# A change to a kernel

A Trainium2 kernel in raw Bass. Each change is traced through the code before it is run; then its result is given, and at the end why.

## The kernel

This version passes the check below. Parts that the changes do not touch are left out, as marked.

~~~python
from contextlib import ExitStack
import concourse.bass as bass
from concourse import mybir
P = 128
F32 = mybir.dt.float32
I32 = mybir.dt.int32
ALU = mybir.AluOpType
ACT = mybir.ActivationFunctionType
AX_X = mybir.AxisListType.X
GROUP = 4
GROUPS = 4
RING = GROUP * GROUPS
MIN_SLOTS = 20
TOP = 8
END_PARTS = ((0, 2), (2, 1), (3, 1))
OWN_SLOTS = 5
DICE_EPS = 0.001
BN_EPS = 1e-05
CHUNK = 256
FILLERS = (10, 5)
def recommender_kernel(nc, items, users, history, item_table, user_table, W1, b1, g1, be1, a1,
                       W2, b2, g2, be2, a2, W3, b3, out):
    B, HIST = history.shape
    N_ITEM, D = item_table.shape
    N_USER = user_table.shape[0]
    D_IN, D1 = W1.shape
    D2 = W2.shape[1]
    TILES = B // P
    KX, M1, M2 = D_IN // P, D1 // P, D2 // P
    spans = [(0, P), (P, P)] + [(b, CHUNK) for b in range(CHUNK, B, CHUNK)]
    N_SPANS = len(spans)
    NARROW = 2
    DIRECT = 4
    QUARTER = 4 * P
    Z_DVE = 2
    FIRST = 2 * P
    EARLY = 8
    LOW, HIGH = HIST // 2, HIST - MIN_SLOTS
    BINS = HIGH - LOW + 1
    LAST, LAST_ITEM = N_USER - 1, N_ITEM - 1
    SLOTS = TILES * HIST
    COLS = SLOTS + HIST + 2 * RING
    PAIRS = SLOTS // GROUP + TILES + 1
    assert D == P and D_IN == 3 * P and B % CHUNK == 0 and TILES * P == B
    assert CHUNK == 2 * P and N_USER % 2 == 0 and BINS * TILES <= 512 and 2 * TILES * TILES <= 512
    with ExitStack() as ctx:
        def sb(name, shape, dt=F32):
            return ctx.enter_context(nc.sbuf_tensor(name, shape, dt))
        def sem(name):
            return ctx.enter_context(nc.semaphore(name))
        h1 = sb("h1", [P, M1, B])
        w1 = sb("w1", [P, KX, D1])
        w2 = sb("w2", [P, M1, D2])
        wide = sb("wide", [P, 4 * B])
        work = sb("work", [P, 3 * M1 * CHUNK])
        WHOSE, OUT = HIST, HIST + 2
        ROW = HIST + 4
        people = wide[:, 0:TILES * ROW].rearrange("p (t x) -> p t x", x=ROW)
        at = TILES * ROW
        own_rows = [wide[:, at + i * TILES * D:at + (i + 1) * TILES * D].rearrange("p (s d) -> p s d", d=D) for i in range(2)]
        at += 2 * TILES * D
        slot_no = wide[:, at:at + COLS]
        at += COLS
        own_places = [room.rearrange("p (s b) -> p s b", b=P)
                      for room in (wide[:, at:at + OWN_SLOTS * P], work[:, 3 * M1 * CHUNK - OWN_SLOTS * P:3 * M1 * CHUNK])]
        assert at + OWN_SLOTS * P <= 4 * B
        n_idx = TILES * HIST
        assert 2 * M1 == TILES
        places = h1[:, :, B - 2 * P:B].rearrange("p m (j b) -> p m j b", b=P)
        assert n_idx <= B - 2 * P
        hist_raw = h1[:, 0, 0:n_idx].bitcast(I32)
        hist_fix = h1[:, 1, 0:n_idx]
        is_last = h1[:, 2, 0:n_idx]
        hist_low = h1[:, 3, 0:n_idx]
        bin_ranks = h1[:, 4, 0:BINS * TILES]
        slot_part = h1[:, 5, 0:TILES * TILES]
        reached = h1[:, 6, 0:BINS * TILES]
        stream = work[:, 0:COLS].bitcast(I32)
        raw = work[:, COLS:COLS + GROUP * PAIRS]
        score = work[:, COLS + GROUP * PAIRS:COLS + 2 * GROUP * PAIRS]
        assert COLS + 2 * GROUP * PAIRS <= 3 * M1 * CHUNK
        h2 = wide[:, 0:M2 * B].rearrange("p (m b) -> p m b", m=M2)
        dev = [work[:, i * M1 * CHUNK:(i + 1) * M1 * CHUNK] for i in range(3)]
        gate = h1.rearrange("p m b -> p (m b)")[:, 0:TILES * D2].rearrange("p (t f) -> p t f", f=D2)
        zw = h1.rearrange("p m b -> p (m b)")[:, TILES * D2:2 * TILES * D2].rearrange("p (m b) -> p m b", m=M2)
        assert 2 * TILES * D2 <= M1 * B
        back = w1.rearrange("p k n -> p (k n)")[:, 4 * CHUNK:4 * CHUNK + TILES * P].rearrange("p (t b) -> p t b", b=P)
        assert 4 * CHUNK + TILES * P <= KX * D1
        col_tree = w1.rearrange("p k n -> p (k n)")[:, 0:4 * CHUNK]
        ids_raw = sb("ids_raw", [P, 2 * TILES], I32)
        ids_fix = sb("ids_fix", [P, 2 * TILES])
        ids_far = sb("ids_far", [P, 2 * TILES])
        ids_upto = sb("ids_upto", [P, 2 * TILES])
        goes_on = sb("goes_on", [P, 2 * TILES])
        own_sum = sb("own_sum", [P, 2 * TILES])
        own_idx = sb("own_idx", [P, 2 * TILES], I32)
        next_row = sb("next_row", [P, 2, D])
        next_idx = sb("next_idx", [P, 2], I32)
        lasts_row = sb("lasts_row", [P, TILES])
        rank_row = sb("rank_row", [P, TILES])
        rank_sb = sb("rank_sb", [P, TILES])
        more_places = [sb(f"more_places{i}", [P, P]) for i in range(2)]
        own_rank = sb("own_rank", [P, 2, TILES])
        most_f = sb("most_f", [1, 2])
        more = sb("more", [1, 2], I32)
        half_no = sb("half_no", [P, 1])
        last_no = sb("last_no", [P, 1])
        bin_no = sb("bin_no", [P, BINS])
        col_no = sb("col_no", [P, P])
        tile_floor = sb("tile_floor", [P, TILES])
        not_after = sb("not_after", [P, TILES, TILES])
        not_before = sb("not_before", [P, P])
        bin_rows = sb("bin_rows", [P, BINS])
        bin_ends = sb("bin_ends", [P, BINS])
        bin_base = sb("bin_base", [P, BINS])
        whose = sb("whose", [P, TILES, 2])
        fewest = sb("fewest", [P, TILES])
        fewest_no = sb("fewest_no", [P, TILES])
        left = sb("left", [P, TILES])
        slots = sb("slots", [P, TILES])
        tile_slots = sb("tile_slots", [P, TILES], I32)
        ends_f = sb("ends_f", [P, TILES + 1])
        ends = sb("ends", [P, TILES + 1], I32)
        top = sb("top", [P, TOP])
        slot_idx = sb("slot_idx", [P, RING], I32)
        rows = sb("rows", [P, RING, D])
        dev_sq = rows.rearrange("p j d -> p (j d)")
        assert RING * D >= M1 * CHUNK
        prod = sb("prod", [P, GROUP, D])
        scaled = sb("scaled", [P, GROUP, D])
        ranked = sb("ranked", [P, 2, ROW])
        own = sb("own", [P, 2, D])
        last_row = sb("last_row", [P, D])
        last_item = sb("last_item", [P, D])
        last_prod = sb("last_prod", [P, D])
        last_score = sb("last_score", [P, 1])
        last_weight = sb("last_weight", [P, 1])
        last_scaled = sb("last_scaled", [P, D])
        both_T = sb("both_T", [P, 2 * P])
        pooled_T = sb("pooled_T", [P, P])
        ident = sb("ident", [P, P])
        mean_of1 = sb("mean_of1", [P, P])
        ones = sb("ones", [P, P])
        n_par = 3 * M1 + 4 * M2
        par_rows = sb("par_rows", [n_par, P])
        par = sb("par", [P, n_par])
        alphas = sb("alphas", [P, 2])
        rest = sb("rest", [P, 2])
        over = sb("over", [P, 2])
        bias3 = sb("bias3", [P, 1])
        stats1 = sb("stats1", [P, M1, TILES, 6])
        stats2 = sb("stats2", [P, M2, N_SPANS - 1, 6])
        mv = sb("mv", [P, M1, 2])
        mv_end = sb("mv_end", [P, M1, 2])
        bn_v = sb("bn_v", [P, M1])
        bn_s = sb("bn_s", [P, M1])
        bn_r = sb("bn_r", [P, M1])
        bn_m = sb("bn_m", [P, M1])
        scale1 = sb("scale1", [P, M1])
        shift1 = sb("shift1", [P, M1])
        scale2 = sb("scale2", [P, M2])
        shift2 = sb("shift2", [P, M2])
        col_sum = sb("col_sum", [P, CHUNK])
        sq_sum = sb("sq_sum", [P, CHUNK])
        var_eps = sb("var_eps", [P, 1])
        root = [sb(f"root{i}", [P, CHUNK]) for i in range(2)]
        stats3 = sb("stats3", [P, TILES, 6])
        mv3 = sb("mv3", [P, TILES, 2])
        var2 = sb("var2", [P, TILES])
        root2 = sb("root2", [P, TILES])
        inv2 = sb("inv2", [P, TILES])
        guess = sb("guess", [P, TILES - EARLY])
        minus_arg = sb("minus_arg", [P, TILES])
        y_sum = sb("y_sum", [P, TILES])
        root_dry = sb("root_dry", [P, 1])
        at_place = sb("at_place", [P, TILES, TILES])
        y_placed = sb("y_placed", [P, TILES, TILES])
        y_out = sb("y_out", [P, TILES])
        b1c, g1c, be1c = (par[:, i * M1:(i + 1) * M1] for i in range(3))
        b2c, g2c, be2c, w3c = (par[:, 3 * M1 + i * M2:3 * M1 + (i + 1) * M2] for i in range(4))
        ps = ctx.enter_context(nc.psum_tensor("ps", [P, 8, 512], F32))
        most_ps = ps[0:1, 0, 0:2 * P].rearrange("p (i b) -> p i b", b=P)
        bins_ps = ps[:, 2, 0:BINS]
        before_ps = ps[:, 2, 64:64 + BINS]
        ids_neg = ps[:, 1, 0:2 * TILES]
        ids_slot = ps[:, 1, 32:32 + 2 * TILES]
        ids_in = ps[:, 1, 64:64 + 2 * TILES]
        lasts = ps[:, 1, 96:96 + TILES]
        lasts_cut = ps[:, 1, 112:112 + TILES]
        rank = ps[:, 0, 2 * P:2 * P + TILES]
        rank_bins = ps[:, 1, 144:144 + TILES]
        same = ps[:, 1, 256:512].rearrange("p (t u) -> p t u", u=TILES)
        own_slots = [ps[:, 3, i * TILES * TILES:(i + 1) * TILES * TILES].rearrange("p (s t) -> p s t", t=TILES) for i in range(2)]
        hist_sign = [ps[:, 4 + 2 * i:6 + 2 * i, :].rearrange("p a f -> p (a f)")[:, 0:n_idx // 2] for i in range(2)]
        in_bin = ps[:, 4, 0:BINS * TILES].rearrange("p (c t) -> p c t", t=TILES)
        rows_ps = ps[:, 6, 0:ROW]
        own_ps = ps[:, 7, 0:2 * D]
        filler_ps = ps[:, 7, 3 * P:4 * P]
        par_ps = ps[:, 2, 256:256 + n_par]
        pooled_ps = ps[:, 1, 0:P]
        l1_ps = ps[:, 2:4, :].rearrange("p a (m b) -> p (a m) b", b=P)
        user_now = ps[:, 4, 0:D]
        turn_ps = ps[:, 5, 0:2 * P]
        l2_ps = [ps[:, 2 * i:2 * i + 2, :].rearrange("p a (m b) -> p (a m) b", b=CHUNK) for i in range(2)]
        idle_ps = ps[:, 0, 0:P]
        avg_ps = [ps[:, 4 + 3 * i, 0:CHUNK] for i in range(2)]
        inv_ps = [ps[:, 5, i * CHUNK:(i + 1) * CHUNK] for i in range(2)]
        var_ps = ps[:, 6, 0:CHUNK]
        counted_ps = [ps[:, i, :] for i in range(3)]
        turned_ps = [ps[:, 3 + i, :] for i in range(2)]
        y_ps = ps[:, 0, 0:TILES]
        weighted_ps = [ps[:, 5 + i, :] for i in range(3)]
        ids_loaded = sem("ids_loaded")
        hist_loaded = [sem(f"hist_loaded{i}") for i in range(2)]
        par_loaded = sem("par_loaded")
        alphas_loaded = sem("alphas_loaded")
        last_loaded = sem("last_loaded")
        w1_loaded = sem("w1_loaded")
        w2_loaded = sem("w2_loaded")
        consts_made = sem("consts_made")
        prep = sem("prep")
        slots_counted = sem("slots_counted")
        most_turned = sem("most_turned")
        most_ready = sem("most_ready")
        own_found = sem("own_found")
        next_found = [sem(f"next_found{i}") for i in range(2)]
        own_moved = [sem(f"own_moved{i}") for i in range(2)]
        own_landed = [sem(f"own_landed{i}") for i in range(2)]
        own_ranked = sem("own_ranked")
        dried = sem("dried")
        signs_made = sem("signs_made")
        hist_fixed = sem("hist_fixed")
        keys_low = sem("keys_low")
        keys_fixed = sem("keys_fixed")
        flags_set = sem("flags_set")
        bins_counted = sem("bins_counted")
        bins_summed = sem("bins_summed")
        places_found = sem("places_found")
        more_found = [sem(f"more_found{i}") for i in range(2)]
        more_used = [sem(f"more_used{i}") for i in range(2)]
        own_places_found = [sem(f"own_places_found{i}") for i in range(2)]
        whose_kept = sem("whose_kept")
        plan_ready = sem("plan_ready")
        par_turned = sem("par_turned")
        par_ready = sem("par_ready")
        own_placed = [sem(f"own_placed{i}") for i in range(2)]
        rows_placed = sem("rows_placed")
        tile_kept = sem("tile_kept")
        slot_no_made = sem("slot_no_made")
        turned = sem("turned")
        both_kept = sem("both_kept")
        top_found = sem("top_found")
        keys_cut = sem("keys_cut")
        sorted_out = sem("sorted_out")
        idx_ready = sem("idx_ready")
        landed = [sem(f"landed{j}") for j in range(RING)]
        arrived = sem("arrived")
        stream_over = sem("stream_over")
        user_set = sem("user_set")
        item_set = sem("item_set")
        user_kept = sem("user_kept")
        last_dotted = sem("last_dotted")
        last_weighed = sem("last_weighed")
        last_ready = sem("last_ready")
        multiplied = sem("multiplied")
        dotted = sem("dotted")
        scored = sem("scored")
        slot_scaled = sem("slot_scaled")
        rows_free = sem("rows_free")
        end_scaled = sem("end_scaled")
        end_multiplied = sem("end_multiplied")
        end_dotted = sem("end_dotted")
        end_scored = sem("end_scored")
        slot_summed = sem("slot_summed")
        pooled = sem("pooled")
        pooled_kept = sem("pooled_kept")
        l1_done = sem("l1_done")
        l1_kept = sem("l1_kept")
        stats_done = sem("stats_done")
        passed = sem("passed")
        aggregated = [sem(f"aggregated{n}") for n in (1, 2)]
        bn_rooted = [sem(f"bn_rooted{n}") for n in (1, 2)]
        bn_step = [sem(f"bn_step{n}") for n in (1, 2)]
        bn_ready = [sem(f"bn_ready{n}") for n in (1, 2)]
        normed_act = sem("normed_act")
        normed_other = sem("normed_other")
        normed_first = sem("normed_first")
        col_step = sem("col_step")
        col_summed = sem("col_summed")
        avg_ready = sem("avg_ready")
        dev_ready = sem("dev_ready")
        squared = sem("squared")
        sq_step = sem("sq_step")
        sq_summed = sem("sq_summed")
        var_ready = sem("var_ready")
        rooted = sem("rooted")
        inverted = sem("inverted")
        arg_ready = sem("arg_ready")
        gated = sem("gated")
        dice_done = sem("dice_done")
        l2_done = sem("l2_done")
        l2_kept = sem("l2_kept")
        l2_stats_done = sem("l2_stats_done")
        z_normed = sem("z_normed")
        z_first = sem("z_first")
        z_turned = sem("z_turned")
        z_weighted = sem("z_weighted")
        z_for_count = sem("z_for_count")
        z_counted = sem("z_counted")
        zw_pool = sem("zw_pool")
        guessed = sem("guessed")
        var2_ready = sem("var2_ready")
        rooted2 = sem("rooted2")
        inv2_step = sem("inv2_step")
        arg2_ready = sem("arg2_ready")
        gated2 = sem("gated2")
        y_summed = sem("y_summed")
        backs_made = sem("backs_made")
        y_moved = sem("y_moved")
        y_home = sem("y_home")
        y_kept = sem("y_kept")
        stored = sem("stored")
        N_CONSTS = 16
        N_FIRST, N_IDENT = 3, 5
        def hold(eng, semaphore, value):
            if not isinstance(value, int):
                eng.wait_ge(semaphore, value)
                eng.sem_inc(passed, 1)
            elif value > 0:
                eng.wait_ge(semaphore, value)
        def end_of(eng, t):
            return eng.value_load(ends[0:1, t + 1:t + 2], min_val=MIN_SLOTS * (t + 1), max_val=HIST * (t + 1))
        def more_of(eng, i):
            return eng.value_load(more[0:1, i:i + 1], min_val=1, max_val=TILES - OWN_SLOTS)
        def chunk(c):
            return slice(spans[c][0], spans[c][0] + spans[c][1])
        def tiles_of(c):
            return range(spans[c][0] // P, (spans[c][0] + spans[c][1]) // P)
        def dev_of(c):
            return dev[c % 3][:, 0:M1 * spans[c][1]]
        def by_block(flat, m):
            return flat.rearrange("p (m b) -> p m b", m=m)
        def stats_of(c):
            return () if c == 0 else (0, slice(0, CHUNK)) if c == 1 else (c - 1, chunk(c))
        def by_other(c):
            return range(3, M1) if c == 0 else range(0, M1) if c in (2, 4) else range(5, M1) if c == 3 else range(M1 - 2, M1)
        def others(c):
            return sum(len(by_other(x)) for x in range(1, c + 1))
# ... lines 349 to 373 left out
        def _(pool):
# ... lines 375 to 385 left out
            nc.gpsimd.memset(ones[:, :], 1.0).then_inc(consts_made, 1)
            nc.gpsimd.iota(bin_no[:, :], [[1, BINS]], base=LOW, channel_multiplier=0,
                           allow_small_or_imprecise_dtypes=True).then_inc(consts_made, 1)
            nc.gpsimd.memset(not_before[:, :], -1.0).then_inc(consts_made, 1)
# ... lines 390 to 405 left out
            def gather_own(i, of, idx):
                nc.gpsimd.indirect_dma_start(of, None, (user_table, item_table)[i],
                                             bass.IndirectOffsetOnAxis(idx, 0)).then_inc(own_landed[i], 16)
# ... lines 409 to 413 left out
            for i in range(2):
                with pool.Fori(0, more_of(pool, i)) as s:
                    hold(pool, own_moved[i], s + 1)
                    nc.gpsimd.tensor_copy(next_idx[:, i:i + 1], own_idx[:, bass.ds(s + (i * TILES + OWN_SLOTS), 1)]).then_inc(next_found[i], 1)
                    hold(pool, next_found[i], s + 1)
                    gather_own(i, next_row[:, i, :], next_idx[:, i:i + 1])
            def gather(q, j):
                s = q * GROUP + j
                nc.gpsimd.indirect_dma_start(rows[:, s, :], None, user_table,
                                             bass.IndirectOffsetOnAxis(slot_idx[:, s:s + 1], 0)).then_inc(landed[s], 16)
            def relay(q, count):
                for j in range(GROUP):
                    pool.wait_ge(landed[q * GROUP + j], count)
                    pool.sem_inc(arrived, 1)
# ... lines 428 to 435 left out
            assert RING == 16
            with pool.Fori(1, rings) as r:
                for q in range(GROUPS):
                    hold(pool, idx_ready, GROUPS * r + (q + 1))
# ... lines 440 to 450 left out
            def normalise(c):
                for k in by_other(c):
                    nc.gpsimd.tensor_scalar(h1[:, k, chunk(c)], h1[:, k, chunk(c)], scale1[:, k:k + 1],
                                            shift1[:, k:k + 1], ALU.mult, ALU.add).then_inc(normed_other, 1)
# ... lines 455 to 477 left out
        def _(dve):
# ... lines 479 to 497 left out
            def find_own(i, c, n, at):
                square = [P, TILES, TILES]
                nc.vector.tensor_tensor(own_slots[i], ids_slot[:, c].unsqueeze(1).to_broadcast(square),
                                        col_no[:, 0:TILES].unsqueeze(2).to_broadcast(square), ALU.is_equal).then_inc(prep, 1)
                dve.wait_ge(prep, at + 1)
                by_slot = slot_part.rearrange("p (s t) -> p s t", t=TILES)
                nc.vector.tensor_tensor(by_slot, own_slots[i], ids_fix[:, c].unsqueeze(1).to_broadcast(square), ALU.mult).then_inc(prep, 1)
                dve.wait_ge(prep, at + 2)
                nc.vector.tensor_reduce(own_sum[:, c], by_slot, AX_X, ALU.add).then_inc(prep, 1)
                dve.wait_ge(prep, at + 3)
                nc.vector.tensor_copy(own_idx[:, c], own_sum[:, c]).then_inc(own_found, 1)
# ... lines 509 to 529 left out
            dve.wait_ge(prep, 20)
            nc.vector.tensor_tensor(in_bin, lasts_cut.unsqueeze(1).to_broadcast([P, BINS, TILES]),
                                    bin_no[:, :].unsqueeze(2).to_broadcast([P, BINS, TILES]), ALU.is_equal).then_inc(prep, 1)
            dve.wait_ge(prep, 21)
            nc.vector.tensor_reduce(bin_rows[:, :], in_bin, AX_X, ALU.add).then_inc(bins_counted, 1)
# ... lines 535 to 542 left out
            dve.wait_ge(bins_summed, 2)
            nc.vector.tensor_tensor_scan(bin_ends[:, :], ones[:, 0:BINS], bins_ps, 0.0, ALU.mult, ALU.add).then_inc(prep, 1)
            dve.wait_ge(prep, 26)
            nc.vector.tensor_tensor(bin_base[:, :], bin_ends[:, :], before_ps, ALU.add).then_inc(prep, 1)
            dve.wait_ge(prep, 27)
            ranks3 = bin_ranks.rearrange("p (t c) -> p t c", c=BINS)
            nc.vector.tensor_tensor(ranks3, in_bin.rearrange("p c t -> p t c"),
                                    bin_base[:, :].unsqueeze(1).to_broadcast([P, TILES, BINS]), ALU.mult).then_inc(prep, 1)
            dve.wait_ge(prep, 28)
            nc.vector.tensor_reduce(rank_bins, ranks3, AX_X, ALU.add).then_inc(prep, 1)
            dve.wait_ge(prep, 29)
            nc.vector.tensor_tensor(rank, rank_bins, rank_row[:, :], ALU.add).then_inc(prep, 1)
            dve.wait_ge(prep, 30)
            def find_places(t, j):
                shape = [P, M1, P]
                nc.vector.scalar_tensor_tensor(places[:, :, j, :],
                                               rank.rearrange("p (m j) -> p m j", j=2)[:, :, j].unsqueeze(2).to_broadcast(shape),
                                               -float(t * P), col_no[:, 0:P].unsqueeze(1).to_broadcast(shape),
                                               ALU.add, ALU.is_equal).then_inc(places_found, 1)
            def find_own_places(i, t):
                shape = [P, OWN_SLOTS, P]
                nc.vector.scalar_tensor_tensor(own_places[i], own_rank[:, i, 0:OWN_SLOTS].unsqueeze(2).to_broadcast(shape),
                                               -float(t * P), col_no[:, 0:P].unsqueeze(1).to_broadcast(shape),
                                               ALU.add, ALU.is_equal).then_inc(own_places_found[i], 1)
                with dve.Fori(0, own_more[i]) as s:
                    hold(dve, more_used[i], own_more[i] * t + s + 1)
                    nc.vector.scalar_tensor_tensor(more_places[i][:, :], own_rank[:, i, bass.ds(s + OWN_SLOTS, 1)].to_broadcast([P, P]),
                                                   -float(t * P), col_no[:, 0:P],
                                                   ALU.add, ALU.is_equal).then_inc(more_found[i], 1)
# ... lines 572 to 581 left out
            def find_top(t, before):
                hold(dve, keys_cut, before)
                nc.vector.max(top[:, :], ranked[:, t % 2, 0:HIST]).then_inc(top_found, 1)
            def hand_top(col, before):
                hold(dve, top_found, before + 1)
                nc.vector.tensor_scalar(stream[:, bass.ds(col, TOP)], top[:, :], -1.0, float(LAST), ALU.mult, ALU.add).then_inc(sorted_out, 1)
            def cut_top(t, before):
                hold(dve, sorted_out, before + 1)
                of = ranked[:, t % 2, 0:HIST]
                nc.vector.match_replace(of, top[:, :], of, 0.0).then_inc(keys_cut, 1)
# ... lines 592 to 604 left out
            dve.wait_ge(prep, 33)
            by_tile = reached.rearrange("p (t c) -> p t c", c=BINS)
            nc.vector.tensor_tensor(by_tile, bin_ends[:, :].unsqueeze(1).to_broadcast([P, TILES, BINS]),
                                    tile_floor[:, :].unsqueeze(2).to_broadcast([P, TILES, BINS]), ALU.is_le).then_inc(prep, 1)
            dve.wait_ge(prep, 34)
            nc.vector.tensor_reduce(fewest[:, :], by_tile, AX_X, ALU.add).then_inc(prep, 1)
# ... lines 611 to 622 left out
            def slots_of(t):
                return dve.value_load(tile_slots[0:1, t:t + 1], min_val=MIN_SLOTS, max_val=HIST)
            def rounds_of(slots):
                return (slots + (TOP - 1)) >> 3
            begin = [0, slots_of(0)]
            first_rounds = rounds_of(begin[1])
            with dve.Fori(RING // TOP, first_rounds) as r:
                find_top(0, r)
                hand_top(r * TOP, r)
# ... lines 632 to 647 left out
            def layer1_stats(t):
                dve.wait_ge(l1_kept, M1 * (t + 1))
                for m in range(M1):
                    nc.vector.bn_stats(stats1[:, m, t, :], h1[:, m, t * P:(t + 1) * P]).then_inc(stats_done, 1)
# ... lines 652 to 672 left out
            def weigh_end(g, t, bound):
                for i, (j, n) in enumerate(END_PARTS):
                    hold(dve, arrived, g * GROUP + (j + n))
                    part = bass.ds(g * GROUP + (t * GROUP + j), n)
                    nc.vector.tensor_tensor(prod[:, j:j + n, :], rows[:, bass.ds((g & (GROUPS - 1)) * GROUP + j, n), :],
                                            user_now.unsqueeze(1).to_broadcast([P, n, D]), ALU.mult).then_inc(end_multiplied, 1)
                    dve.wait_ge(end_multiplied, i + 1)
                    nc.vector.tensor_reduce(raw[:, part], prod[:, j:j + n, :], AX_X, ALU.add).then_inc(end_dotted, 1)
                    dve.wait_ge(end_dotted, i + 1)
                    nc.vector.scalar_tensor_tensor(score[:, part], slot_no[:, bass.ds(g * GROUP + j, n)], bound, raw[:, part],
                                                   ALU.is_lt, ALU.mult).then_inc(end_scored, 1)
            sorted_before = [first_rounds]
            for t in range(TILES):
# ... lines 686 to 718 left out
                def group(r):
                    if isinstance(r, int) and not t:
                        return r
                    return (dve.snap(r + g0) if t else r).with_bounds(max_val=HIST * (t + 1) // GROUP - 1)
                from_begin = ends_f[:, t:t + 1]
                if last:
# ... lines 725 to 733 left out
                    nc.vector.tensor_tensor(means, means, b1c.unsqueeze(2).to_broadcast([P, M1, 2]), ALU.subtract).then_inc(bn_step[0], 1)
                    with dve.Fori(GROUPS, g1 - g0) as r:
                        weigh(group(r), t, ALU.is_ge, from_begin, True)
                else:
# ... lines 738 to 742 left out
                    if t == 0:
                        take_parameters()
                    with dve.Fori(2, rounds) as r:
                        weigh(group(r), t, ALU.is_ge, from_begin, True, r)
                    with dve.Fori(rounds, g1 - g0) as r:
                        weigh(group(r), t, ALU.is_ge, from_begin, True)
                if t + 2 < TILES:
# ... lines 750 to 789 left out
            def center(c):
                w = spans[c][1]
                dve.wait_ge(avg_ready, c + 1)
                if c >= 3:
                    dve.wait_ge(dice_done, 2 * (c - 2))
                nc.vector.tensor_tensor(by_block(dev_of(c), M1), h1[:, :, chunk(c)],
                                        avg_ps[c % 2][:, 0:w].unsqueeze(1).to_broadcast([P, M1, w]),
                                        ALU.subtract).then_inc(dev_ready, 1)
# ... lines 798 to 826 left out
            def invert(c):
                w = spans[c][1]
                dve.wait_ge(rooted, c + 1)
                nc.vector.reciprocal(inv_ps[c % 2][:, 0:w], root[c % 2][:, 0:w]).then_inc(inverted, 1)
            def scale(c):
                w = spans[c][1]
                dve.wait_ge(inverted, c + 1)
                nc.vector.tensor_tensor(by_block(dev_of(c), M1), by_block(dev_of(c), M1),
                                        inv_ps[c % 2][:, 0:w].unsqueeze(1).to_broadcast([P, M1, w]),
                                        ALU.mult).then_inc(arg_ready, 1)
            def mix(c):
                dve.wait_ge(gated, c + 1)
                if c == 0:
                    dve.wait_ge(par_ready, 6)
                for half in (slice(0, 4), slice(4, M1)):
                    nc.vector.scalar_tensor_tensor(h1[:, half, chunk(c)], by_block(dev_of(c), M1)[:, half, :], over[:, 0:1],
                                                   h1[:, half, chunk(c)], ALU.add, ALU.mult).then_inc(dice_done, 1)
            def count_chunk(c):
                at, users_at = stats_of(c)
                dve.wait_ge(l2_kept, M2 * (c + 1))
                for k in range(M2):
                    nc.vector.bn_stats(stats2[:, k, at, :], h2[:, k, users_at]).then_inc(l2_stats_done, 1)
# ... lines 849 to 901 left out
            def count(t):
                dve.wait_ge(z_for_count, t + 1)
                nc.vector.bn_stats(stats3[:, t, :], counted_ps[t % 3]).then_inc(z_counted, 1)
            def aggregate(t):
                dve.wait_ge(z_counted, t + 1)
                nc.vector.bn_aggr(mv3[:, t, :], stats3[:, t, :]).then_inc(bn_step[1], 1)
            def spread(of):
                dve.wait_ge(bn_step[1], M2 + 3 + of.stop)
                nc.vector.tensor_scalar(var2[:, of], mv3[:, of, 1], float(D2), D2 * DICE_EPS,
                                        ALU.mult, ALU.add).then_inc(var2_ready, 1)
            def make_args(of, before):
                dve.wait_ge(inv2_step, before)
                nc.vector.scalar_tensor_tensor(minus_arg[:, of], mv3[:, of, 0], -1.0, inv2[:, of],
                                               ALU.mult, ALU.mult).then_inc(arg2_ready, 1)
            def invert_root(of):
                y, v, x = inv2[:, of], var2[:, of], guess[:, :]
                dve.wait_ge(var2_ready, 2)
                nc.vector.tensor_scalar(y.bitcast(I32), v.bitcast(I32), -0.5, float(0x5f3759df), ALU.mult, ALU.add).then_inc(guessed, 1)
                for i in range(3):
                    dve.wait_ge(guessed, 3 * i + 1)
                    nc.vector.tensor_tensor(x, y, y, ALU.mult).then_inc(guessed, 1)
                    dve.wait_ge(guessed, 3 * i + 2)
                    nc.vector.scalar_tensor_tensor(x, x, -0.5, v, ALU.mult, ALU.mult).then_inc(guessed, 1)
                    dve.wait_ge(guessed, 3 * i + 3)
                    nc.vector.scalar_tensor_tensor(y, x, 1.5, y, ALU.add, ALU.mult).then_inc(guessed if i < 2 else inv2_step, 1)
            def sum_up(t):
                dve.wait_ge(gated2, t + 1)
                dve.wait_ge(z_weighted, t + 1)
                nc.vector.scalar_tensor_tensor(gate[:, t, :], gate[:, t, :], over[:, 1:2], weighted_ps[t % 3],
                                               ALU.add, ALU.mult, accum_out=y_sum[:, t:t + 1]).then_inc(y_summed, 1)
# ... lines 932 to 954 left out
        def _(act):
# ... lines 956 to 973 left out
            def keep_rows(t):
                act.wait_ge(rows_placed, t + 1)
                if t >= 2:
                    act.wait_ge(user_kept, t - 1)
                    act.wait_ge(item_set, t - 1)
                nc.scalar.activation(ranked[:, t % 2, :], rows_ps, ACT.Copy).then_inc(tile_kept, 1)
                nc.scalar.activation(whose[:, t, :], rows_ps[:, WHOSE:WHOSE + 2], ACT.Copy).then_inc(whose_kept, 1)
            keep_rows(0)
            act.wait_ge(most_ready, 1)
            for i in range(2):
                with act.Fori(0, more_of(act, i)) as s:
                    hold(act, own_landed[i], s * 16 + (OWN_SLOTS + 1) * 16)
                    nc.scalar.activation(own_rows[i][:, bass.ds(s + OWN_SLOTS, 1), :], next_row[:, i, :], ACT.Copy).then_inc(own_moved[i], 1)
# ... lines 987 to 990 left out
            def keep_layer1(t, first):
                act.wait_ge(l1_done, 2 * t + first // 4 + 1)
                if t == TILES - 1:
                    act.wait_ge(stats_done, M1 * t + first + 4)
                for m in range(first, first + 4):
                    nc.scalar.activation(h1[:, m, t * P:(t + 1) * P], l1_ps[:, m, :], ACT.Identity,
                                         bias=b1c[:, m:m + 1]).then_inc(l1_kept, 1)
            def scale_rows(g, t, after):
                by_slot = t == TILES - 1 and after is end_scaled
                if not by_slot:
                    hold(act, scored, g + (t + 1))
                for j in range(GROUP):
                    if by_slot:
                        act.wait_ge(end_scored, END_PARTS.index(max(part for part in END_PARTS if part[0] <= j)) + 1)
                    hold(act, slot_summed, g * GROUP + (t * GROUP + j - GROUP + 1 + GROUP))
                    nc.scalar.activation(scaled[:, j, :], rows[:, bass.ds((g & (GROUPS - 1)) * GROUP + j, 1), :], ACT.Copy,
                                         scale=score[:, bass.ds(g * GROUP + (t * GROUP + j), 1)]).then_inc(
                                             slot_scaled if j < GROUP - 1 else after, 1)
            for t in range(TILES):
# ... lines 1010 to 1016 left out
                for i in range(3):
# ... lines 1018 to 1021 left out
                    elif t:
                        keep_layer1(t - 1, 4 * i - 4)
                with act.Fori(g0 + 3, g1) as g:
                    scale_rows(g, t, rows_free)
                if t + 2 < TILES:
# ... lines 1027 to 1039 left out
            def normalise(c):
                for k in range(M1):
                    if k not in by_other(c):
                        nc.scalar.activation(h1[:, k, chunk(c)], h1[:, k, chunk(c)], ACT.Identity,
                                             bias=shift1[:, k:k + 1], scale=scale1[:, k:k + 1]).then_inc(normed_act, 1)
            def take_root(c):
                w = spans[c][1]
                act.wait_ge(var_ready, c + 1)
                if c >= 2:
                    act.wait_ge(inverted, c - 1)
                nc.scalar.activation(root[c % 2][:, 0:w], var_ps[:, 0:w], ACT.Sqrt, bias=var_eps[:, 0:1]).then_inc(rooted, 1)
            def square(c):
                if c:
                    act.wait_ge(sq_summed, c)
                else:
                    act.wait_ge(stream_over, 1)
                act.wait_ge(dev_ready, c + 1)
                nc.scalar.activation(dev_sq[:, 0:M1 * spans[c][1]], dev_of(c), ACT.Square).then_inc(squared, 1)
            def open_gate(c):
                act.wait_ge(arg_ready, c + 1)
                nc.scalar.activation(dev_of(c), dev_of(c), ACT.Sigmoid).then_inc(gated, 1)
            def keep_layer2(c):
                w = spans[c][1]
                for k in range(M2):
                    act.wait_ge(l2_done, 2 * c + k // 2 + 1)
                    nc.scalar.activation(h2[:, k, chunk(c)], l2_ps[c % 2][:, k, 0:w], ACT.Identity,
                                         bias=b2c[:, k:k + 1], scale=rest[:, 0:1]).then_inc(l2_kept, 1)
            normalise(0)
            normalise(1)
            square(0)
            normalise(3)
            take_root(0)
            square(1)
            open_gate(0)
            take_root(1)
            square(2)
            open_gate(1)
            take_root(2)
            keep_layer2(0)
            open_gate(2)
            for c in range(3, N_SPANS):
                square(c)
                keep_layer2(c - 2)
                take_root(c)
                if c + 2 < N_SPANS:
                    normalise(c + 2)
                open_gate(c)
            keep_layer2(N_SPANS - 2)
            keep_layer2(N_SPANS - 1)
            act.wait_ge(aggregated[1], 1)
            nc.scalar.activation(bn_s[:, 0:M2], bn_v[:, 0:M2], ACT.Sqrt).then_inc(bn_rooted[1], 1)
            act.wait_ge(bn_ready[1], 1)
            def normalise_z(k, of):
                nc.scalar.activation(h2[:, k, of], h2[:, k, of], ACT.Identity, bias=shift2[:, k:k + 1],
                                     scale=scale2[:, k:k + 1]).then_inc(z_normed, 1)
            for k in range(Z_DVE, M2):
                normalise_z(k, slice(0, FIRST))
            for k in range(M2):
                normalise_z(k, slice(FIRST, QUARTER))
            for q in range(1, B // QUARTER):
                for k in range(M2):
                    normalise_z(k, slice(q * QUARTER, (q + 1) * QUARTER))
                if q == B // QUARTER - 2:
                    act.wait_ge(var2_ready, 1)
                    nc.scalar.activation(root2[:, 0:EARLY], var2[:, 0:EARLY], ACT.Sqrt).then_inc(rooted2, 1)
            for t in range(TILES):
                if t == 0 or t == EARLY:
                    act.wait_ge(arg2_ready, 1 if t == 0 else 2)
                act.wait_ge(z_turned, t + 1)
                nc.scalar.activation(gate[:, t, :], turned_ps[t % 2], ACT.Sigmoid, bias=minus_arg[:, t:t + 1],
                                     scale=inv2[:, t:t + 1]).then_inc(gated2, 1)
        @block.tensor
        def _(pe):
            pe.wait_ge(consts_made, N_IDENT)
            pe.wait_ge(slots_counted, 1)
            for i in range(2):
                upto = ids_upto[:, (i + 1) * TILES - 1:(i + 1) * TILES]
                mm = nc.tensor.transpose(most_ps[:, i, :], upto, ident[:, :])
            mm.then_inc(most_turned, 1)
            pe.wait_ge(consts_made, N_CONSTS)
            def warm_up(count):
                for _ in range(count):
                    nc.tensor.matmul(filler_ps, ident[:, :], not_before[:, :], start=True, stop=True)
            pe.wait_ge(hist_fixed, 2)
            warm_up(FILLERS[0])
            pe.wait_ge(bins_counted, 1)
            nc.tensor.matmul(bins_ps, ones[:, :], bin_rows[:, :], start=True, stop=True).then_inc(bins_summed, 1)
            nc.tensor.matmul(before_ps, not_before[:, :], bin_rows[:, :], start=True, stop=True).then_inc(bins_summed, 1)
            warm_up(FILLERS[1])
            def place_keys(t, j):
                pe.wait_ge(places_found, 2 * t + 1 + j)
                if j == 0 and t:
                    pe.wait_ge(tile_kept, t)
                    pe.wait_ge(whose_kept, t)
                for m in range(M1):
                    mm = nc.tensor.matmul(rows_ps, places[:, m, j, :], people[:, 2 * m + j, :],
                                          start=(j == 0 and m == 0), stop=(j == 1 and m == M1 - 1), skip_group_check=True)
                if j == 1:
                    mm.then_inc(rows_placed, 1)
            def place_own(i, t):
                pe.wait_ge(own_places_found[i], t + 1)
                if t == 0:
                    hold(pe, own_moved[i], own_more[i] + 1)
                elif i == 0:
                    pe.wait_ge(user_kept, t)
                    pe.wait_ge(item_set, t)
                of = own_ps[:, i * D:(i + 1) * D]
                def first(s):
                    return nc.tensor.matmul(of, own_places[i][:, s, :], own_rows[i][:, s, :], start=(i == 0 and s == 0),
                                            stop=(i == 1 and s == OWN_SLOTS - 1), skip_group_check=True)
                first(0)
                with pe.Fori(0, own_more[i]) as s:
                    hold(pe, more_found[i], own_more[i] * t + s + 1)
                    nc.tensor.matmul(of, more_places[i][:, :], own_rows[i][:, bass.ds(s + OWN_SLOTS, 1), :], start=False, stop=False,
                                     skip_group_check=True).then_inc(more_used[i], 1)
                for s in range(1, OWN_SLOTS):
                    mm = first(s)
                mm.then_inc(own_placed[i], 1)
            for used in more_used:
                pe.sem_inc(used, 1)
            pe.wait_ge(keys_fixed, 2)
            pe.wait_ge(flags_set, 2)
            place_keys(0, 0)
            place_keys(0, 1)
            own_more = [more_of(pe, i) for i in range(2)]
            place_own(0, 0)
            pe.wait_ge(par_loaded, 16 * 7)
            nc.tensor.transpose(par_ps, par_rows[:, :], ident[0:n_par, 0:n_par]).then_inc(par_turned, 1)
            place_keys(1, 0)
            place_keys(1, 1)
            place_own(1, 0)
            pe.wait_ge(w1_loaded, 16)
            pe.wait_ge(plan_ready, 1)
            begin = [0]
            pe.sem_inc(slot_summed, GROUP)
            def keep_busy(count):
                for _ in range(count):
                    nc.tensor.matmul(idle_ps, ident[:, :], ident[:, :], start=True, stop=True)
            def layer1_own(t, blocks):
                if blocks.start == 0:
                    pe.wait_ge(both_kept, t + 1)
                if t:
                    pe.wait_ge(l1_kept, M1 * (t - 1) + blocks.stop)
                for m in blocks:
                    for k, of in ((0, P), (2, 0)):
                        nc.tensor.matmul(l1_ps[:, m, :], w1[:, k, m * P:(m + 1) * P], both_T[:, of:of + P],
                                         start=(k == 0 and m == blocks.start), stop=False, skip_group_check=True)
            def layer1_pooled(t):
                pe.wait_ge(pooled_kept, t + 1)
                for m in range(M1):
                    mm = nc.tensor.matmul(l1_ps[:, m, :], w1[:, 1, m * P:(m + 1) * P], pooled_T[:, :],
                                          start=False, stop=True, skip_group_check=True)
                    if m % 4 == 3:
                        mm.then_inc(l1_done, 1)
            def add_rows(g, t, end):
                for j in range(GROUP):
                    if j < GROUP - 1:
                        hold(pe, slot_scaled, g * (GROUP - 1) + (t * (GROUP - 1) + j + 1))
                    elif end:
                        pe.wait_ge(end_scaled, t + 1)
                    else:
                        hold(pe, rows_free, g + 1)
                    nc.tensor.matmul(pooled_ps, scaled[:, j, :], ident[:, :], start=False, stop=False,
                                     skip_group_check=True).then_inc(slot_summed, 1)
            for t in range(TILES):
                begin.append(end_of(pe, t))
                g0, g1 = begin[t] >> 2 if t else 0, begin[t + 1] >> 2
                pe.wait_ge(last_ready, t + 1)
                if t:
                    pe.wait_ge(pooled_kept, t)
                nc.tensor.matmul(pooled_ps, last_scaled[:, :], ident[:, :], start=True, stop=False,
                                 skip_group_check=True)
                add_rows(g0, t, False)
                pe.wait_ge(user_kept, t + 1)
                pe.wait_ge(item_set, t + 1)
                if t:
                    pe.wait_ge(both_kept, t)
                nc.tensor.transpose(turn_ps[:, 0:P], own[:, 0, :], ident[:, :])
                nc.tensor.transpose(turn_ps[:, P:2 * P], own[:, 1, :], ident[:, :]).then_inc(turned, 1)
                if t + 1 < TILES:
                    place_own(0, t + 1)
                if t:
                    layer1_pooled(t - 1)
                add_rows(g0 + 1, t, False)
                if t + 1 < TILES:
                    place_own(1, t + 1)
                if t + 2 < TILES:
                    place_keys(t + 2, 0)
                add_rows(g0 + 2, t, False)
                layer1_own(t, range(0, 4))
                add_rows(g0 + 3, t, False)
                layer1_own(t, range(4, M1))
                with pe.Fori(g0 + 4, g1) as g:
                    add_rows(g, t, False)
                if t + 2 < TILES:
                    place_keys(t + 2, 1)
                if t == TILES - 1:
                    keep_busy(8)
                add_rows(g1, t, True)
                pe.wait_ge(slot_summed, g1 * GROUP + (t * GROUP + 2 * GROUP))
                pe.sem_inc(pooled, 1)
            layer1_pooled(TILES - 1)
            keep_busy(12)
            pe.wait_ge(w2_loaded, 16)
            pe.wait_ge(slot_no_made, 3)
            pe.wait_ge(l1_kept, M1 * TILES)
            def product(c, o):
                w = spans[c][1]
                if o == 0 and c >= 2:
                    pe.wait_ge(l2_kept, M2 * (c - 1))
                for k in range(M1):
                    if o == 0 and k % 4 == 0:
                        pe.wait_ge(dice_done, 2 * c + k // 4 + 1)
                    mm = nc.tensor.matmul(l2_ps[c % 2][:, o, 0:w], w2[:, k, o * P:(o + 1) * P], h1[:, k, chunk(c)],
                                          start=(k == 0), stop=(k == M1 - 1))
                if o % 2:
                    mm.then_inc(l2_done, 1)
            def average(c, blocks):
                w = spans[c][1]
                if c >= 2:
                    pe.wait_ge(dev_ready, c - 1)
                for k in blocks:
                    if k in by_other(c):
                        pe.wait_ge(normed_other if c else normed_first, (others(c - 1) if c else 0) + k - by_other(c).start + 1)
                    else:
                        pe.wait_ge(normed_act, sum(M1 - len(by_other(x)) for x in range(c)) + k + 1)
                    mm = nc.tensor.matmul(avg_ps[c % 2][:, 0:w], mean_of1[:, :], h1[:, k, chunk(c)],
                                          start=(k == 0), stop=(k == M1 - 1))
                if blocks.stop == M1:
                    mm.then_inc(avg_ready, 1)
            def average_sum(c):
                pe.wait_ge(dev_ready, c - 1)
                pe.wait_ge(col_summed, c - DIRECT + 1)
                nc.tensor.matmul(avg_ps[c % 2][:, 0:spans[c][1]], mean_of1[:, :], col_sum[:, 0:spans[c][1]],
                                 start=True, stop=True).then_inc(avg_ready, 1)
            def variance(c):
                w = spans[c][1]
                if c:
                    pe.wait_ge(rooted, c)
                pe.wait_ge(sq_summed, c + 1)
                nc.tensor.matmul(var_ps[:, 0:w], ones[:, :], sq_sum[:, 0:w], start=True, stop=True).then_inc(var_ready, 1)
            average(0, range(M1))
            average(1, range(M1))
            average(2, range(0, 5))
            variance(0)
            average(2, range(5, M1))
            average(3, range(M1))
            variance(1)
            for o in range(M2):
                product(0, o)
            variance(2)
            for o in range(M2):
                product(1, o)
            for c in range(2, N_SPANS):
                product(c, 0)
                if c + 1 < N_SPANS:
                    variance(c + 1)
                product(c, 1)
                if c + 2 < N_SPANS:
                    average_sum(c + 2)
                product(c, 2)
                product(c, 3)
            def turn_to_count(t):
                if t * P == FIRST:
                    pe.wait_ge(z_normed, 2 * M2 - Z_DVE)
                elif t % (QUARTER // P) == 0:
                    pe.wait_ge(z_normed, (M2 * (t * P // QUARTER + 1) if t else 0) + M2 - Z_DVE)
                if t >= 3:
                    pe.wait_ge(z_counted, t - 2)
                for k in range(M2):
                    mm = nc.tensor.transpose(counted_ps[t % 3][:, k * P:(k + 1) * P], h2[:, k, t * P:(t + 1) * P], ident[:, :])
                mm.then_inc(z_for_count, 1)
            def turn(t):
                if t >= 2:
                    pe.wait_ge(gated2, t - 1)
                for k in range(M2):
                    mm = nc.tensor.transpose(turned_ps[t % 2][:, k * P:(k + 1) * P], h2[:, k, t * P:(t + 1) * P], ident[:, :])
                mm.then_inc(z_turned, 1)
            def turn_weighted(t):
                pe.wait_ge(zw_pool, M2 * (t * P // QUARTER + 1))
                if t >= 3:
                    pe.wait_ge(y_summed, t - 2)
                for k in range(M2):
                    mm = nc.tensor.transpose(weighted_ps[t % 3][:, k * P:(k + 1) * P], zw[:, k, t * P:(t + 1) * P], ident[:, :])
                mm.then_inc(z_weighted, 1)
            HOME = 8
            def move_home(t):
                pe.wait_ge(y_moved, t + 1)
                mm = nc.tensor.matmul(y_ps, back[:, t, :], y_placed[:, t, :], start=(t == 0), stop=(t == TILES - 1),
                                      skip_group_check=True)
                if t == TILES - 1:
                    mm.then_inc(y_home, 1)
            pe.wait_ge(l2_kept, M2 * N_SPANS)
            pe.wait_ge(z_first, Z_DVE)
            for t in range(TILES - 4):
                turn_to_count(t)
            turn(0)
            turn(1)
            for t in range(3):
                turn_weighted(t)
            for t in range(TILES - 4, TILES):
                turn_to_count(t)
            for t in range(2, TILES):
                turn(t)
                if t >= 6:
                    turn_weighted(t - 3)
                if t == HOME:
                    pe.wait_ge(backs_made, 2 * TILES)
                    pe.wait_ge(z_counted, TILES)
                if t >= HOME:
                    move_home(t - HOME)
            for t in range(TILES - 3, TILES):
                turn_weighted(t)
            for t in range(TILES - HOME, TILES):
                move_home(t)
_INS = ['r_items', 'r_users', 'r_history_users', 'L0_rec_item_table', 'L0_rec_user_table', 'L0_rec_W1', 'L0_rec_b1',
        'L0_rec_g1', 'L0_rec_be1', 'L0_rec_a1', 'L0_rec_W2', 'L0_rec_b2', 'L0_rec_g2', 'L0_rec_be2', 'L0_rec_a2',
        'L0_rec_W3', 'L0_rec_b3']
_OUTS = [((2048, 1), 'float32')]
def kernel(**inputs):
    import numpy as _np
    import concourse.bacc as _bacc
    from concourse import mybir as _mybir
    from concourse.bass_utils import run_bass_kernel_spmd as _run
    nc = _bacc.Bacc("TRN2", target_bir_lowering=False, num_devices=1)
    arrays, args = {}, []
    for name in _INS:
        a = _np.ascontiguousarray(inputs[name])
        arrays[f"in_{name}_dram"] = a
        args.append(nc.dram_tensor(f"in_{name}_dram", a.shape, _mybir.dt.from_np(a.dtype), kind="ExternalInput").ap())
    for i, (shape, dtype) in enumerate(_OUTS):
        dt = _mybir.dt.from_np(_np.dtype(dtype))
        args.append(nc.dram_tensor(f"out_{i}_dram", shape, dt, kind="ExternalOutput").ap())
    recommender_kernel(nc, *args)
    r = _run(nc, [arrays], core_ids=[0])
    got = tuple(r.results[0][f"out_{i}_dram"] for i in range(len(_OUTS)))
    return got[0]
~~~

## The check

Each version is built for the chip and then run in the instruction-level simulator with its race detector on. The run must end, and the outputs must be finite and agree with the reference within bounds. A version can fail by a data race, a semaphore race, a deadlock, NaN or inf, wrong values, a read of memory that it has not written, or a refusal by the build. The simulator fills memory that was never written with NaN and refuses most reads of bytes that still belong to an earlier tile. The race detector takes semaphore waits and drains, with what follows from them, as order. Queue order serves between TensorE's matmuls and transposes, except in the row-tile case below; on another engine it does not order a compute instruction's write after an earlier compute instruction's read, whatever the distance. It also counts as data races, when nothing orders them, two engines on one PSUM bank and 32-partition quadrant, reads included; two matmuls from different row tiles of one tiling mode into one bank and quadrant; and two Pool instructions in which different Q7 cores both read or both write the same 16 partitions, the cores being counted from each operand's start partition. A wait on an engine's compute instruction covers its earlier compute instructions. Most reads of SBUF or PSUM bytes last written under another tensor's name are refused, padding included.

## Change 1, to the kernel above

~~~diff
--- before.py
+++ after.py
@@ -187,7 +187,7 @@
         ids_in = ps[:, 1, 64:64 + 2 * TILES]
         lasts = ps[:, 1, 96:96 + TILES]
         lasts_cut = ps[:, 1, 112:112 + TILES]
-        rank = ps[:, 0, 2 * P:2 * P + TILES]
+        rank = ps[:, 4, BINS * TILES:(BINS + 1) * TILES]
         rank_bins = ps[:, 1, 144:144 + TILES]
         same = ps[:, 1, 256:512].rearrange("p (t u) -> p t u", u=TILES)
         own_slots = [ps[:, 3, i * TILES * TILES:(i + 1) * TILES * TILES].rearrange("p (s t) -> p s t", t=TILES) for i in range(2)]
@@ -1201,9 +1201,14 @@
                         hold(pe, rows_free, g + 1)
                     nc.tensor.matmul(pooled_ps, scaled[:, j, :], ident[:, :], start=False, stop=False,
                                      skip_group_check=True).then_inc(slot_summed, 1)
+            BETWEEN = 4
+            IN_LOOP = 10
             for t in range(TILES):
                 begin.append(end_of(pe, t))
                 g0, g1 = begin[t] >> 2 if t else 0, begin[t + 1] >> 2
+                if t == 0:
+                    with pe.Fori(0, 10):
+                        keep_busy(4)
                 pe.wait_ge(last_ready, t + 1)
                 if t:
                     pe.wait_ge(pooled_kept, t)
@@ -1227,12 +1232,16 @@
                     place_keys(t + 2, 0)
                 add_rows(g0 + 2, t, False)
                 layer1_own(t, range(0, 4))
+                keep_busy(BETWEEN)
                 add_rows(g0 + 3, t, False)
                 layer1_own(t, range(4, M1))
+                keep_busy(BETWEEN)
                 with pe.Fori(g0 + 4, g1) as g:
                     add_rows(g, t, False)
+                    keep_busy(IN_LOOP)
                 if t + 2 < TILES:
                     place_keys(t + 2, 1)
+                    keep_busy(BETWEEN)
                 if t == TILES - 1:
                     keep_busy(8)
                 add_rows(g1, t, True)
~~~

### Trace

1. Hunks in order.
 - `rank` moves from bank 0, columns 256:272, to bank 4, columns `BINS*TILES:(BINS+1)*TILES`.
 - `BETWEEN = 4` and `IN_LOOP = 10` are added on TensorE. At t = 0 a ten-trip `Fori` of `keep_busy(4)` comes before the `last_ready` wait.
 - `keep_busy(BETWEEN)` follows both halves of `layer1_own` and `place_keys(t + 2, 1)`. `keep_busy(IN_LOOP)` follows each `add_rows` in the register loop.
 - All of these write `idle_ps`, bank 0, columns 0:128, and read `ident`. No semaphore is touched.

2. Does the new `rank` fit its bank? P = 128 and B = 2048, so TILES = 16. HIST is not printed. The `wide` assert sums to 16(HIST+4) + 4096 + 17·HIST + 32 + 640 = 33·HIST + 4832 ≤ 8192, so HIST ≤ 101. `hist_sign` takes two banks for `n_idx // 2` = 8·HIST columns, which is needed only above HIST = 64. The likely value is 100: LOW = 50, HIGH = 80, BINS = 31. Then `in_bin` is 0:496 and `rank` is 496:512, ending exactly on the bank. HIST = 101 would end at 528, but is an unlikely size.

3. Does `rank` overlap `user_now`, bank 4 columns 0:128? The overlap needs BINS·16 < 128, hence BINS below 8 and HIST below about 55. Anything needing the two-bank `hist_sign` gives BINS of at least 13, start 208 or higher. The columns are disjoint for those shapes.

4. Could earlier bank 4 contents clash? `hist_sign[0]` covers 800 columns over banks 4 and 5 at HIST = 100, including 496:512. It belongs to the key preparation that leads to `lasts_cut`, while `rank` is written only after `dve.wait_ge(prep, 29)`. `in_bin` is read by VectorE at prep 28, before that. The write `tensor_tensor(rank, rank_bins, rank_row[:, :], ALU.add)` keeps one PSUM input and a 4-byte output, and `dve.wait_ge(prep, 30)` stands before the `find_places` reads. The bytes keep the name `ps`.

5. Can another engine use bank 4 while VectorE reads `rank`? The PSUM page of the Trainium skill makes any two engines on one bank and quadrant collide, disjoint columns included. `weigh_end` reads `user_now` on VectorE. Its writer is left out. `keep_rows(t)` on ScalarE waits for `user_kept` and `item_set` at t − 1 before overwriting a `ranked` buffer that VectorE sorts, which fits those being VectorE increments. That suggests `user_now` is VectorE-owned, but does not prove it. TensorE reaches bank 4 next through `avg_ps[0]`, after the whole stream. By then `place_keys(15, 1)` has passed `places_found` 32, covering every `find_places` read; the VectorE reads of `user_now` lie behind the `end_scaled` chain.

6. Do the fillers meet anyone in bank 0? Old `rank` there would have been read by `find_places` during these fillers; that reader has gone. The other early occupant is `most_ps`, written by the TensorE transposes and consumed for `most_ready`. Before the loop at t = 0, TensorE has waited on `places_found` and `plan_ready`, long after. `l2_ps[0]`, `counted_ps[0]` and `y_ps` come after the stream. Bank 0 is thus TensorE's alone while t runs 0 to 15.

7. Do fillers damage an open accumulation? `start=True` clears written-bits in bank 0 only. Open groups are `pooled_ps` in bank 1, `l1_ps` in banks 2 and 3, `rows_ps` in 6 and `own_ps` in 7. The last two stay open across fillers, untouched. Filler against filler is TensorE in order, all with K = 128 from partition 0, so one row tile. `ident` was covered by `consts_made`.

8. Do loop counts or waits shift? The first trip, g = g0 + 4, runs `add_rows` with its unchanged four holds, then ten plain matmuls; a middle trip and g1 − 1 are alike. With g0 = 0 and 20 slots, g1 = 5 and there is one trip. `add_rows(g1, t, True)` keeps its values and `slot_summed` still rises four per group. Each `keep_busy` matmul waits for nothing, so no cycle can form. The t = 0 loop has a fixed ten trips and 40 matmuls, with no handle needed. `pe.sem_inc(pooled, 1)` still follows the explicit `slot_summed` wait.

9. No fault is certain. The riskiest new access is `find_places` reading `rank` beside `user_now` in bank 4; the printed `weigh_end` read is on VectorE, the same engine, while the unseen `user_now` writer leaves some risk of a bank conflict. A small HIST would instead overlap `user_now`. The bank 0 fillers are clear of readers because of the `rank` move itself. The forecast is a pass.

Verdict before the run: it passes the check (chance of passing: 73 in 100).

### Result

The version passed the check. It also gave the right result on a Trainium2 chip.

## Why change 1 passed

A near version failed with a data race:

~~~text
PsumBankConflict: PSUM bank conflict (core 0): DVE READ(ps) and the earlier PE WRITE(ps) both use PSUM bank 0, partitions 0-31, and nothing orders them: the earlier instruction is PE instruction #84 and engine DVE is only synchronized with PE instructions through #64.
Prior Instruction I-15241 :  PE Matmult out=[dt.float32@ps_set:[[4096, 128], [1, 128]]] in=[dt.float32@ident_set:[[128, 128], [1, 128]], dt.float32@ident_set:[[128, 128], [1, 128]]] start_tensor_calc=True stop_tensor_calc=True tile_size=(128, 128) tile_position=(0, 0) 
[cut]
~~~

From that version to this one:

~~~diff
--- before.py
+++ after.py
@@ -188,5 +188,5 @@
         lasts = ps[:, 1, 96:96 + TILES]
         lasts_cut = ps[:, 1, 112:112 + TILES]
-        rank = ps[:, 0, 2 * P:2 * P + TILES]
+        rank = ps[:, 4, BINS * TILES:(BINS + 1) * TILES]
         rank_bins = ps[:, 1, 144:144 + TILES]
         same = ps[:, 1, 256:512].rearrange("p (t u) -> p t u", u=TILES)
~~~

The place most easily broken is bank 0. The change adds `keep_busy` matmuls from t = 0 onward, and `idle_ps = ps[:, 0, 0:P]` lies there. `find_places` reads `rank` on VectorE for later tiles while those fillers run. `rank = ps[:, 4, BINS * TILES:(BINS + 1) * TILES]` keeps it right by taking the reader out of that bank.

The near version differs only in that line, with `rank = ps[:, 0, 2 * P:2 * P + TILES]`. Its message names a DVE read and an earlier PE matmul of `ident` by `ident` on bank 0, partitions 0-31. That matmul is a `keep_busy` filler; the read is likely `find_places` on `rank`, as the message prints no DVE instruction. DVE was synchronized with PE through #64, the filler was #84. Disjoint columns do not help: the PSUM page of the Trainium skill makes the hazard one of bank and quadrant.

The old kernel kept `rank` in bank 0 safely because its fillers came only at t = `TILES - 1` and later. By then `place_keys(15, 1)`, issued at t = 13, had waited for `places_found` 32, so every `find_places` read was done.

In bank 4 the printed stream-time neighbour, `user_now`, is read by VectorE, the same engine; TensorE's `avg_ps[0]` comes after the stream.

The trace in hindsight. Step 6 decided it: fillers would have met the `find_places` reads in bank 0, and "that reader has gone". This is the real cause.

Step 7 is false in part. It lists `own_ps` among the open groups and says "The last two stay open across fillers". `place_own(1, t + 1)` issues the closing `stop` before `add_rows(g0 + 2, t, False)`, ahead of every filler of that tile but the ten-trip loop at t = 0, which lies between `place_own(1, 0)` and `place_own(0, 1)`. Only `rows_ps` of the two stays open.

Steps 2 and 3 rested on a guessed HIST, step 5 on an unprinted `user_now` writer. The pass shows no bank conflict there and no harmful overlap at the tested size; it does not print HIST or the writer.

To carry over. When filler matmuls are moved earlier, list every other engine's reads and writes of any column of the fillers' PSUM bank that may still come later, and check that a wait orders them or that the tensor has left the bank.
